# A change to a kernel

A Trainium2 kernel in raw Bass. Each change is traced through the code before it is run; then its result is given, and at the end why.

## The inputs

From the reference program:

~~~python
kernel_name = 'mk_vit_tower_postln_d2_tok_img768_r4_590d81'
~~~

The reference program's inputs, by name, type and shape:

~~~text
x: float32 [32, 96, 96, 3]
L0_tok_W_proj: float32 [768, 192]
L0_tok_b_proj: float32 [192]
L0_tok_cls_token: float32 [1, 1, 192]
L0_tok_pos_embedding: float32 [37, 192]
L0_attn_U_Q: float32 [96, 192]
L0_attn_V_Q: float32 [192, 96]
L0_attn_U_K: float32 [96, 192]
L0_attn_V_K: float32 [192, 96]
L0_attn_U_V: float32 [96, 192]
L0_attn_V_V: float32 [192, 96]
L0_attn_bias_q: float32 [192]
L0_attn_bias_k: float32 [192]
L0_attn_bias_v: float32 [192]
L0_attn_M_U: float32 [16, 64]
L0_attn_M_V: float32 [64, 16]
L0_ffn_slots: float32 [64, 192]
L0_ffn_scale: float32 [64]
L0_ffn_fc1_weight: float32 [64, 192, 768]
L0_ffn_fc1_bias: float32 [64, 768]
L0_ffn_fc2_weight: float32 [64, 768, 192]
L0_ffn_fc2_bias: float32 [64, 192]
L0_ffn_norm_weight: float32 [192]
L1_attn_Wq: float32 [192, 384]
L1_attn_Wk: float32 [192, 384]
L1_attn_Wv: float32 [192, 192]
L1_attn_lambda_p: float32 [12, 1, 1]
L1_attn_Wo: float32 [192, 192]
L1_attn_bo: float32 [192]
L1_ffn_P: float32 [8, 192, 16]
L1_ffn_C: float32 [8, 64, 16]
L1_ffn_W1: float32 [8, 64, 16, 32]
L1_ffn_b1: float32 [8, 64, 32]
L1_ffn_W2: float32 [8, 64, 32, 16]
L1_ffn_b2: float32 [8, 64, 16]
L1_ffn_G1: float32 [128, 64]
L1_ffn_g1b: float32 [64]
L1_ffn_G2: float32 [64, 192]
L1_ffn_g2b: float32 [192]
~~~

## The kernel

This version passes the check below. Parts that the changes do not touch are left out, as marked.

~~~python
from contextlib import ExitStack
import concourse.bass as bass
from concourse import mybir
B, T, D = 32, 37, 192
NPATCH = T - 1
PD = 768
PC = PD // 128
NH, HD = 12, 16
HH = NH // 2
FH = D // 2
R0 = 96
RM = 64
SLOTS = 64
# ... lines 14 to 17 left out
QB = 2 * QP
# ... lines 19 to 24 left out
SEG, SR, SM, SH, SK, SG = 8, 16, 64, 32, 4, 64
CH = SM * SH // 128
TC = 396
TP = 3 * TC
TT = 10
TZ = TT * 128
PARTS = 3
ZR = 6 * SR + PARTS
EPS = 1e-5
TINY = 1e-10
LOW = -3.0e38
WORK = 12310
def tower(nc, io):
# ... lines 38 to 41 left out
    AX = mybir.AxisListType.X
    ds = bass.ds
    def spread(ap, axis, n):
        ap = ap.unsqueeze(axis)
        shape = list(ap.shape)
        shape[axis] = n
        return ap.to_broadcast(shape)
    def nth(step, per, n):
        return step * per + n
    def settle(eng, s, value):
        eng.wait_ge(s, value)
        eng.sem_inc(s_settled, 1)
    with ExitStack() as ctx:
        def sb(name, shape, dt=f32):
            return ctx.enter_context(nc.sbuf_tensor(name, shape, dt))
        def sem(name):
            return ctx.enter_context(nc.semaphore(name))
# ... lines 59 to 62 left out
        KH, ZW = 2 * QB * HH * T, SEG * TP // 2
        W1_WORDS = SEG * SM * SH // 2
        W1_AT = PARTS * 4 * TZ // 2 + ZW + 2 * 128 + 2 * SG + D
        early = sb("early", [128, PC * QB * T + PC * D + KH + 2 * SLOTS * B])
        stream = sb("stream", [128, W1_AT + W1_WORDS])
        def tenant(home, rows, at, shape, dt=f32):
            n = 1
            for x in shape:
                n *= x
            words = n // (2 if dt == bf16 else 1)
            ap = home[0:rows, at:at + words]
            if dt != f32:
                ap = ap.bitcast(dt)
            names = "abcde"[:len(shape)]
            kw = {c: x for c, x in zip(names, shape)}
            return ap.rearrange(f"p ({' '.join(names)}) -> p {' '.join(names)}", **kw)
        class Tenants:
            def __init__(self, home, at=0):
                self.home, self.at = home, at
            def __call__(self, shape, dt=f32):
                ap = tenant(self.home, shape[0], self.at, shape[1:], dt)
                n = 1
                for x in shape[1:]:
                    n *= x
                self.at += n // (2 if dt == bf16 else 1)
                assert self.at <= self.home.shape[1], (self.at, self.home.shape)
                return ap
# ... lines 90 to 100 left out
        w1s = tenant(stream, ZR, W1_AT, [SEG, SM * SH], bf16)
# ... lines 102 to 106 left out
        gate_parts = tenant(stream, 128, 0, [PARTS, 4, TZ], bf16)
        zs = tenant(stream, ZR, PARTS * 4 * TZ // 2, [SEG, TP], bf16)
        ws = tenant(early, PARTS * 32, 0, [2 * SEG, TP], bf16)
        ident = sb("ident", [128, 128])
        hmask = sb("hmask", [FH, HH])
        bmask = sb("bmask", [FH, FH])
        rowc = sb("rowc", [128, 6, D])
# ... lines 114 to 135 left out
        b2s = w([128, PARTS, 4, 128], bf16)
        gate_sel = w([PARTS * 32, SM // 8, 128], bf16)
# ... lines 138 to 145 left out
        out1_b = sb("out1_b", [SG, 1])
# ... lines 147 to 149 left out
        work = sb("work", [128, WORK])
        w = Tenants(work)
# ... lines 152 to 166 left out
        shared = w.at
# ... lines 168 to 170 left out
        sq = attn2
# ... lines 172 to 177 left out
        xn_pair = tenant(work, 128, shared + 2 * QB * H_STRIDE + 2 * QT, [QP, 130])
        r = Tenants(stream, 2 * (TALL + SHORT + FC2 + HID))
# ... lines 180 to 185 left out
        cw = sb("cw", [128, QP, 2 * SLOTS])
        w = Tenants(work, shared)
        tall_ring = w([128, 2, GS * B])
        short_ring = w([128, 2, GS * B])
        hidden = w([128, 2, 2, HID // 2])
        hidden_t = w([128, 2, HC, 128])
        y_out = w([128, 2, D])
# ... lines 193 to 221 stand in the diff
        s_prep_pe = sem("s_prep_products")
        s_prep_dve = sem("s_prep_taken")
        s_prep_pool = sem("s_prep_powers")
        s_patches = sem("s_patches_loaded")
        s_wpatch = sem("s_patch_weights_loaded")
# ... lines 227 to 236 left out
        ATTENTION = ("q_made k_made v_made q_ready k_ready_a k_ready_v v_ready scores row_max shifted probs "
# ... lines 238 to 260 left out
        SMALL_LOADS = [
            (ident, "ident"), (hmask, "hmask"), (bmask, "bmask"), (rowc, "rowc"), (lam, "lam"),
            (v_q_t, "v_q_t"), (u_q_t, "u_q_t"), (v_k_t, "v_k_t"), (u_k, "u_k"), (v_v_t, "v_v_t"), (u_v, "u_v"),
            (m_u, "m_u"), (m_v, "m_v"), (bias_qk, "bias_qk"), (slots, "slots"), (slot_scale, "slot_scale"),
            (slot_sel, "slot_sel"), (out1_b, "out1_b")]
        SMALL = 16 * len(SMALL_LOADS)
        def pe_turn(pe, L, it, src, ready, per, past=0):
            for j in range(QP):
                pe.wait_ge(ready, nth(it, per, past * per + j + 1))
                for kc in range(2):
                    at = ((j % 2) * 2 + kc) * 128
                    mm = pe.transpose(P[0:FH, 4 + j // 2, at:at + ROWS],
                                      src[0:ROWS, j, kc * FH:(kc + 1) * FH], ident[0:ROWS, 0:ROWS])
                if j % 2:
                    mm.then_inc(L["h_turned"], 1)
        def take_turned(eng, copy, L, it, g, dst):
            eng.wait_ge(L["h_turned"], nth(it, 2, g + 1))
            src = P[0:FH, 4 + g, :].rearrange("p (j k e r) -> p j k e r", j=2, k=2, e=2)
            for j in range(2):
                copy(dst[:, :, 4 * g + 2 * j:4 * g + 2 * j + 2, 0:T], src[:, j, :, :, 0:T]).then_inc(L["h_t"], 1)
# ... lines 281 to 332 left out
        def pe_mix(pe, L, it, maps, u):
# ... lines 334 to 339 left out
            for e in range(2):
                for hp in range(HH):
                    w2 = 2 * (HD + 1)
# ... lines 343 to 346 left out
        def pe_attention(pe, L, it, maps, k_heads, after_first=None, before_turn=None, beside_mix=None):
# ... lines 348 to 361 left out
        def act_q(act, L, it, maps, which, bias, k_heads):
            for m in which:
                for mc in range(2):
                    act.wait_ge(L["q_made"], nth(it, 2 * maps, 2 * m + mc + 1))
                    act.activation(q_t[:, m, mc, :], P[0:FH, 4 * m + mc, 0:QT], ACT.Identity,
                                   bias=0.0 if bias is None else bias[:, mc:mc + 1]).then_inc(L["q_ready"], 1)
# ... lines 368 to 415 left out
        def act_attention(act, L, it, maps, after_first=None):
# ... lines 417 to 424 left out
        def dve_norm(dve, L, it, maps, u):
# ... lines 426 to 430 left out
            step = nth(it, QP * (2 if maps == 1 else 5), j * (2 if maps == 1 else 5) + 2 * m)
# ... lines 432 to 442 left out
            if m:
                dve.wait_ge(L["normed"], nth(it, U, u + 1))
                dve.tensor_tensor(attn[0:ROWS, j, :], attn[0:ROWS, j, :], attn2[0:ROWS, j % 2, :],
                                  ALU.subtract).then_inc(L["mapped"], 1)
        def dve_attention(dve, L, it, maps, between=None):
# ... lines 448 to 455 left out
        def pe_turn_rows(pe, it, src, ready, turned, bank):
            for j in range(QP):
                pe.wait_ge(ready, nth(it, QP, j + 1))
                for kc in range(2):
                    at = ((j % 2) * 2 + kc) * ROWS
# ... lines 461 to 479 left out
        def ln_scale(dve, L, it, src, dst):
            dve.wait_ge(L["rstd"], nth(it, 1, 1))
            for j in range(QP):
                dve.tensor_scalar(dst[0:ROWS, j, :], src[0:ROWS, j, :], mv[0:ROWS, j, 0:1], rstd[0:ROWS, j:j + 1],
                                  ALU.subtract, ALU.mult).then_inc(L["h_out"], 1)
        def pool_rstd(pool, L, it):
            settle(pool, L["mv"], nth(it, QP, QP))
            pool.tensor_scalar(var_e[0:ROWS, :], mv[0:ROWS, :, 1], EPS, None, ALU.add).then_inc(L["var"], 1)
# ... lines 488 to 490 left out
        w = Tenants(stream, PARTS * 4 * TZ // 2 + ZW)
        z_proj = w([FH, 2, 128])
        out1_w = w([128, 2, SG])
        out2_w = w([SG, D])
        w = Tenants(early, SEG * TP)
        score_w = w([128, SEG * SM])
        w = Tenants(work, moe_end)
# ... lines 498 to 500 left out
        out_t = tenant(combine_all[:, :, :].rearrange("p a b -> p (a b)"), SG, 0, [TP])
        y_dram = dram("y_dram", [SLOTS, B, D], f32)
        w1_dram = dram("w1_dram", [PARTS, 128, SM * SH], bf16)
        b1_dram = dram("b1_dram", [PARTS, 128, 128], bf16)
        z_dram = dram("z_dram", [PARTS, 128, TP], bf16)
# ... lines 506 to 537 left out
        s_z = sem("s_z_made")
        s_zc = sem("s_z_taken")
        s_zp = sem("s_z_split_steps")
        s_zd = sem("s_z_parts_stored")
# ... lines 542 to 548 stand in the diff
        s_t4 = sem("s_top4")
        s_rp = sem("s_top_marked")
        s_gs = sem("s_gate_steps")
        s_gate = sem("s_gates")
        s_sh = sem("s_scores_shifted")
        s_ge = sem("s_gate_exps")
        s_gt = sem("s_gates_turned")
        s_g0 = sem("s_gate_first_part")
        s_g1 = sem("s_gate_second_part")
        s_g2 = sem("s_gate_third_part")
        s_gl = sem("s_gate_rest")
        s_ws = sem("s_gate_parts_stacked")
        s_u1 = sem("s_unit_hidden")
        s_bc = sem("s_unit_gate_spread")
        s_ua = sem("s_unit_active")
        s_ug = sem("s_unit_gated")
        s_u2 = sem("s_unit_summed")
        s_ac = sem("s_segments_taken")
        s_o1 = sem("s_out1_made")
        s_ot = sem("s_out1_active")
# ... lines 569 to 583 left out
        def moe_sync(sp):
# ... lines 585 to 588 left out
            def gather(groups, at, to):
                for u in range(2):
                    sp.wait_ge(s_yd[u], 16 + 16 * (groups // 2))
                for e in range(2):
                    sp.dma_start(y2[64 * e + at:64 * e + to, :, :],
                                 y_dram.rearrange("s (p e) d -> e s p d", e=2)[e, at:to]).then_inc(s_y2, 16)
# ... lines 595 to 614 left out
            for k, part in enumerate((0, 0, 0, 1, 1, 2)):
                sp.dma_start(w1s[SR * k:SR * (k + 1), :, :], w1v[part]).then_inc(s_w1s, 16)
            b1v = b1_dram.rearrange("n (o s a) c -> n o s (a c)", o=1, s=SEG)
            for part in range(PARTS):
                sp.dma_start(w1s[6 * SR + part:6 * SR + part + 1, :, :], b1v[part]).then_inc(s_w1s, 16)
# ... lines 620 to 692 left out
        def split_pool(pool):
            def parts(rows, cols, out, base):
                src, left = split_in[0:rows, 0:cols], split_left[0:rows, 0:cols]
                pool.tensor_copy(out[:, 0, :], src).then_inc(s_split, 1)
                pool.wait_ge(s_split, base + 1)
                pool.tensor_tensor(left, src, out[:, 0, :], ALU.subtract).then_inc(s_split, 1)
                pool.wait_ge(s_split, base + 2)
                pool.tensor_copy(out[:, 1, :], left).then_inc(s_split, 1)
                pool.wait_ge(s_split, base + 3)
                pool.tensor_tensor(out[:, 2, :], left, out[:, 1, :], ALU.subtract).then_inc(s_split, 1)
                pool.wait_ge(s_split, base + 4)
# ... lines 704 to 746 left out
            def step(it, first, last):
                if not first:
                    pe.wait_ge(LO["resid"], nth(it, QP, 0))
                pe_qk(pe, L1, it, (1,), w_q1, w_k1)
                pe_v(pe, L1, it, 2, w_v1)
                def x3_taken():
                    pe.wait_ge(LO["h_t"], nth(it, QP, QP))
                pe_attention(pe, L1, it, 2, k_heads1, None if first else lambda: turn_x3(it - 1), x3_taken,
                             None if last else lambda j: combine(it + 1, j))
                if not last:
                    pe_turn(pe, L1, it + 1, h_in, L0["h_out"], QP, QUADS)
                pe_turn_rows(pe, it, attn, L1["mapped"], s_at, 6)
                if not last:
                    pe_qk(pe, L1, it + 1, (0,), w_q1, w_k1)
                for j in range(QP):
                    pe.wait_ge(s_att, nth(it, 2, j // 2 + 1))
                    for kc in range(2):
                        mm = pe.matmul(P[0:ROWS, 4 + j // 2, (j % 2) * D:(j % 2 + 1) * D], tok_t[:, j, kc, :], w_o1[:, kc, :],
                                       start=(kc == 0), stop=(kc == 1), skip_group_check=True)
                    if j % 2:
                        mm.then_inc(s_wo, 1)
# ... lines 768 to 828 left out
            def step(it, first, last):
                act_q(act, L1, it, 2, (1,), None, k_heads1)
                act_attention(act, L1, it, 2, None if first else lambda: take_x3(act, act.copy, it - 1, 0))
                if not last:
                    take_turned(act, act.copy, L1, it + 1, 0, h_t)
                take_rows(act, it, s_at, s_att, 6)
                if not last:
                    act_q(act, L1, it + 1, 2, (0,), None, k_heads1)
# ... lines 837 to 844 left out
            def step(it, first, last):
                if not last:
                    pool.wait_ge(s_mix, nth(it, QP, QP))
                    stage(it + 1)
                    pool_rstd(pool, L0, it + (QUADS + 1))
                pool_rstd(pool, LO, it)
                pool.wait_ge(LO["h_out"], nth(it, QP, QP))
                pool.tensor_tensor(h3_all[0:ROWS, ds(it * QP, QP), :], h_out[0:ROWS, :, :],
                                   spread(rowc[0:ROWS, 5, :], 1, QP), ALU.add).then_inc(s_h3, 1)
# ... lines 854 to 1082 left out
            def shares(q):
                lg = P[0:ROWS, 7, 0:QP * SLOTS].rearrange("p (j s) -> p j s", j=QP)
                lt = P[:, 7, QP * SLOTS:QP * SLOTS + QP * T].rearrange("p (j t) -> p j t", j=QP)
                dve.wait_ge(s_lg, q + 1)
                dve.wait_ge(s_lt, q + 1)
                dve.tensor_reduce(rmx[0:ROWS, 0, :], lg, AX, ALU.max).then_inc(s_cd, 1)
                dve.tensor_reduce(rmx[:, 3, :], lt, AX, ALU.max).then_inc(s_cd, 1)
                dve.wait_ge(s_cd, 11 * q + 1)
                dve.tensor_tensor(cw2[0:ROWS, :, :], lg, spread(rmx[0:ROWS, 0, :], 2, SLOTS), ALU.subtract).then_inc(s_cd, 1)
                dve.wait_ge(s_cd, 11 * q + 2)
                dve.tensor_tensor(dw2[:, :, :], lt, spread(rmx[:, 3, :], 2, T), ALU.subtract).then_inc(s_cd, 1)
# ... lines 1094 to 1181 left out
        def l0_act(act):
# ... lines 1183 to 1195 left out
            def exps(q):
                act.wait_ge(s_cd, 11 * q + 3)
                act.activation(ce[0:ROWS, :, :], cw2[0:ROWS, :, :], ACT.Exp).then_inc(s_ce, 1)
                act.wait_ge(s_cd, 11 * q + 4)
                act.activation(de[:, :, :], dw2[:, :, :], ACT.Exp).then_inc(s_ce, 1)
# ... lines 1201 to 1204 left out
            def slot_rows(q):
# ... lines 1206 to 1209 left out
                take_y(act.copy, q, 1)
            front(0)
            for q in range(QUADS):
# ... lines 1213 to 1219 left out
                if q:
                    exps(q - 1)
# ... lines 1222 to 1230 left out
            exps(QUADS - 1)
            combine_rows(QUADS - 1)
            slot_rows(QUADS - 1)
        def l0_pool(pool):
            for q in range(QUADS):
                settle(pool, L0["mv"], QP * q + QP)
                var = mv[0:ROWS, :, 1]
                pool.tensor_scalar(norms[0:ROWS, 0, :], var, EPS, None, ALU.add).then_inc(s_ms, 1)
                pool.tensor_scalar(norms[0:ROWS, 1, :], var, 1.0 + EPS, EPS * EPS, ALU.mult, ALU.add).then_inc(L0["var"], 1)
                pool.wait_ge(s_ms, 4 * q + 1)
                pool.wait_ge(L0["var"], q + 1)
                pool.tensor_tensor(norms[0:ROWS, 2:4, :], norms[0:ROWS, 0:2, :], spread(negh[0:ROWS, :], 1, 2),
                                   ALU.pow).then_inc(L0["rstd"], 1)
                pool.wait_ge(L0["rstd"], q + 1)
                pool.tensor_tensor(small[0:ROWS, 1, :], norms[0:ROWS, 3, :], norms[0:ROWS, 3, :], ALU.mult).then_inc(s_ms, 1)
                settle(pool, s_n2, QP * q + QP)
                pool.wait_ge(s_ms, 4 * q + 2)
                pool.tensor_tensor(small[0:ROWS, 2, :], small[0:ROWS, 0, :], small[0:ROWS, 1, :], ALU.mult).then_inc(s_ms, 1)
# ... lines 1249 to 1252 left out
                for j in range(QP):
                    pool.tensor_scalar(h1_all[0:ROWS, q * QP + j, :], attn[0:ROWS, j, :], mv[0:ROWS, j, 0:1],
                                       norms[0:ROWS, 2, j:j + 1], ALU.subtract, ALU.mult).then_inc(L0["h_out"], 1)
                settle(pool, s_xn, QP * q + QP)
                if q:
                    settle(pool, s_y, 2 * q)
                pool.tensor_copy(xn_pair[0:ROWS, :, 1:129].rearrange("p j (r a) -> p j r a", a=2)[:, :, :, 0],
                                 xn_q[q % 2][0:ROWS, :, 128:D]).then_inc(s_xp, 1)
        def l0_sync(sp):
            sp.dma_start(w_patch[:, :, :], io["w_patch"]).then_inc(s_wpatch, 16)
# ... lines 1263 to 1270 stand in the diff
                sp.dma_start(dst[:], io[name]).then_inc(s_small, 16)
            moe_sync_first(sp)
            for q in range(1, QUADS):
                sp.wait_ge(s_emb, 2 * q)
# ... lines 1275 to 1285 stand in the diff
            sp.dma_start(w2[:, :, :, :], io["w2"]).then_inc(s_w2, 16)
            sp.wait_ge(s_zp, SPLIT)
            sp.dma_start(z_dram.rearrange("n p t -> p n t"), z_parts[:, :, :]).then_inc(s_zd, 16)
            sp.wait_ge(s_zd, 16)
            zv = z_dram.rearrange("n (s r) t -> n r s t", r=SR)
            for k, part in enumerate((0, 1, 2, 0, 1, 0)):
                sp.dma_start(zs[SR * k:SR * (k + 1), :, :], zv[part]).then_inc(s_zs, 16)
            for n in range(3):
                if n:
                    sp.wait_ge(s_ws, n * STACKED)
                tiles = -(-(n + 1) * TC // 128)
                sp.wait_ge(s_g1, tiles)
                sp.wait_ge(s_g2, tiles)
                for part in range(PARTS):
                    for q in range(4):
# ... lines 1301 to 1310 stand in the diff
            for n, (at, cols) in enumerate(CHUNKS):
                for kc in range(2):
                    mm = pe.matmul(P[:, n, 0:cols], z_proj[:, kc, :],
# ... lines 1314 to 1445 stand in the diff
            dve.wait_ge(s_zp, 1)
            dve.tensor_tensor(z_left[:, :], z[:, 0:TP], z_parts[:, 0, :], ALU.subtract).then_inc(s_zp, 1)
            dve.wait_ge(s_zp, 2)
# ... lines 1449 to 1512 stand in the diff
                    for e in range(2):
                        b = q * QB + 2 * j + e
                        mm = pe.matmul(P[64 * e:64 * e + T, 2 + 2 * (q % 2) + j // 2, (j % 2) * D:(j % 2 + 1) * D],
                                       out_t[:, b * T:(b + 1) * T], out2_w[:, :], start=True, stop=True,
                                       skip_group_check=True)
                    if j % 2:
                        mm.then_inc(s_o2, 1)
        def last_dve(dve):
            def residual(q):
                if q >= 2:
                    dve.wait_ge(LO["h_out"], QP * (QUADS + q - 1))
                for g in range(2):
                    dve.wait_ge(s_o2, 2 * q + g + 1)
                    dve.tensor_tensor(summed[q % 2][0:ROWS, 2 * g:2 * g + 2, :],
                                      P[0:ROWS, 2 + 2 * (q % 2) + g, 0:2 * D].rearrange("p (j d) -> p j d", j=2),
                                      h3_all[0:ROWS, q * QP + 2 * g:q * QP + 2 * g + 2, :], ALU.add).then_inc(LO["resid"], 2)
# ... lines 1529 to 1681 left out
~~~

## The check

Each version is built for the chip and then run in the instruction-level simulator with its race detector on. The run must end, and the outputs must be finite and agree with the reference within bounds. A version can fail by a data race, a semaphore race, a deadlock, NaN or inf, wrong values, a read of memory that it has not written, or a refusal by the build. The simulator fills memory that was never written with NaN and refuses most reads of bytes that still belong to an earlier tile. The race detector takes semaphore waits and drains, with what follows from them, as order. Queue order serves between TensorE's matmuls and transposes, except in the row-tile case below; on another engine it does not order a compute instruction's write after an earlier compute instruction's read, whatever the distance. It also counts as data races, when nothing orders them, two engines on one PSUM bank and 32-partition quadrant, reads included; two matmuls from different row tiles of one tiling mode into one bank and quadrant; and two Pool instructions in which different Q7 cores both read or both write the same 16 partitions, the cores being counted from each operand's start partition. A wait on an engine's compute instruction covers its earlier compute instructions. Most reads of SBUF or PSUM bytes last written under another tensor's name are refused, padding included.

## Change 1, to the kernel above

~~~diff
--- before.py
+++ after.py
@@ -193,29 +193,39 @@
         moe_end = w.at
         w = Tenants(work)
         w2 = w([128, CH, SEG, 32])
+        unit_at = w.at
         act_out = w([128, 4, TC])
-        gated = tenant(work, 128, w.at, [8, TC])
-        w.at += 4 * TC
+        gated = w([128, 8, TC])
+        unit_end = w.at
         z = w([128, TZ])
-        z_left = w([128, TP])
+        mlp_out = w([128, 2, TC])
+        left_a = w([128, SEG * SM])
+        gate_t = w([128, SEG * SM])
+        top8_a = w([128, SEG, 8])
+        top4_a = w([128, SEG, 8])
+        top_e_a = w([128, SEG, SK])
+        gate_sum_a = w([128, 2, SEG])
+        w = Tenants(work, unit_at)
         z_parts = w([128, PARTS, TP], bf16)
-        mlp_out = w([128, 2, TC])
-        w = Tenants(work, CH * SEG * 32)
-        scored = w([128, 2, 2, SEG, SM + SK])
-        z_tile = w([128, 2, 128])
-        top8 = w([128, 2, SEG, 8])
-        top4 = w([128, 2, SEG, 8])
-        top_e = w([128, 2, SEG, SK])
-        gate_sum = w([128, 2, 2, SEG])
-        assert w.at <= CH * SEG * 32 + 8 * TC
+        z_left = tenant(work, 128, w.at, [TP])
+        scored_b = w([128, 2, SEG, SM + SK])
+        gate_e_b = w([128, SEG * SM])
+        gate_b = w([128, SEG * SM])
+        left_b = w([128, SEG * SM])
+        top8_b = w([128, SEG, 8])
+        top4_b = w([128, SEG, 8])
+        top_e_b = w([128, SEG, SK])
+        gate_sum_b = w([128, 2, SEG])
+        assert w.at <= unit_end
+        scored = [tenant(rowc[:, :, :].rearrange("p a d -> p (a d)"), 128, 0, [2, SEG, SM + SK]), scored_b]
+        gate_e = [tenant(cw[:, :, :].rearrange("p j s -> p (j s)"), 128, 0, [SEG * SM]), gate_e_b]
+        gate = [tenant(early, 128, SEG * TP + SEG * SM, [SEG * SM]), gate_b]
+        gate_left, top8, top4 = [left_a, left_b], [top8_a, top8_b], [top4_a, top4_b]
+        top_e, gate_sum = [top_e_a, top_e_b], [gate_sum_a, gate_sum_b]
         w = Tenants(early)
         y2 = w([128, PAIRS, D])
         x3_t = w([FH, 2, B, T])
         comb_r = w([128, QP, ROWS])
-        w = Tenants(work, CH * SEG * 32 + 8 * TC + TZ)
-        gate_e = w([128, 2, SEG * SM])
-        gate = w([128, 2, SEG * SM])
-        gate_left = w([128, 2, SEG * SM])
         P = ctx.enter_context(nc.psum_tensor("P", [128, 8, 512], f32))
         s_small = sem("s_small_loaded")
         s_psum0 = sem("s_psum_cleared")
@@ -542,7 +552,8 @@
         s_zs = sem("s_z_parts_stacked")
         s_set = sem("s_mlp_ones_set")
         s_zb = sem("s_mlp_padding_set")
-        s_zt = sem("s_z_tile")
+        s_gq = sem("s_gates_taken")
+        s_gn = sem("s_gate_exps_scaled")
         s_sc = sem("s_scores_made")
         s_sr = sem("s_scores_taken")
         s_mx = sem("s_top8")
@@ -1263,8 +1274,6 @@
             sp.dma_start(patches[:, :, :, :], io["patches"][0]).then_inc(s_patches, 16)
             sp.sem_inc(s_yt, 2)
             sp.sem_inc(LO["h_t"], QP)
-            sp.sem_inc(s_ot, 1)
-            sp.sem_inc(s_ac, 2)
             for u in range(2):
                 sp.sem_inc(s_yd[u], 16)
             for dst, name in SMALL_LOADS:
@@ -1275,11 +1284,22 @@
                 sp.dma_start(patches[:, :, :, :], io["patches"][q]).then_inc(s_patches, 16)
         CHUNKS = [(n * TC, min(TC, TOK - n * TC)) for n in range(3)]
         SPLIT = 4
-        UNITS = [(sq, hh, c, j) for sq in range(2) for hh in range(2) for c in range(CH // 2) for j in range(4)]
-        NU = len(UNITS)
+        UNITS = [(c, sq, hh, i, j) for c in range(3) for sq in range(2) for hh in range(2) for i in range(CH // 2)
+                 for j in range(4)]
+        NU = len(UNITS) // 3
         AHEAD = 2
         STACKED = 16 * 4 * PARTS
+        FIRST = 4
         PRODUCTS = [(0, 0), (0, 1), (1, 0), (0, 2), (1, 1), (2, 0)]
+        BEGINS = {4: 4, 5: 34, 6: 64, 7: NU + 4, 8: NU + 34, 9: NU + 64}
+        def beside(n, at):
+            for t, begin in BEGINS.items():
+                if n == begin + at:
+                    return t
+        def kit(t):
+            return t % 2 if t < FIRST else 0
+        def earlier(t):
+            return max(t - 1, 0) if t < FIRST else t
         def mlp_sync(sp):
             sp.wait_ge(LO["h_t"], QP + QP * QUADS)
             sp.wait_ge(s_h3, QUADS)
@@ -1301,10 +1321,8 @@
                         dst = ws[32 * part:32 * (part + 1), :, n * TC:(n + 1) * TC]
                         sp.dma_start(dst.rearrange("p (s q) t -> p q s t", q=4)[:, q],
                                      gate_parts[32 * q:32 * (q + 1), part, :, n * TC:(n + 1) * TC]).then_inc(s_ws, 16)
-        def tile_pairs(eng, step):
-            with eng.Fori(0, TT // 2 - 1) as it:
-                step(it, False)
-            step(TT // 2 - 1, True)
+        def columns(t):
+            return slice(t * 128, (t + 1) * 128)
         def mlp_pe(pe):
             pe.wait_ge(LO["h_t"], QP + QP * QUADS)
             pe.wait_ge(s_late2, 16 * 4)
@@ -1314,132 +1332,176 @@
                                    x3_t[:, kc, :, :].rearrange("p b t -> p (b t)")[:, at:at + cols],
                                    start=(kc == 0), stop=(kc == 1))
                 mm.then_inc(s_z, 1)
-            def scores(pair):
-                for u in range(2):
-                    pe.wait_ge(s_zt, nth(pair, 2, u + 1))
-                    pe.matmul(P[:, 4 + u, :], z_tile[:, u, :], score_w[:, :], start=True, stop=True).then_inc(s_sc, 1)
-            def step(it, last):
-                if not last:
-                    pe.wait_ge(s_sr, nth(it, 2, 2))
-                    scores(it + 1)
-                for u in range(2):
-                    pe.wait_ge(s_gate, nth(it, 2, u + 1))
-                    for sg in range(4):
-                        mm = pe.transpose(P[:, 6 + u, sg * 128:(sg + 1) * 128], gate[:, u, sg * 128:(sg + 1) * 128],
-                                          ident[:, :])
-                    mm.then_inc(s_gt, 1)
-            scores(0)
-            tile_pairs(pe, step)
+            def scores(t):
+                if t < FIRST:
+                    pe.wait_ge(s_zc, min(3, -(-(t + 1) * 128 // TC)))
+                    if t >= 2:
+                        pe.wait_ge(s_sr, t - 1)
+                elif t > FIRST:
+                    pe.wait_ge(s_gq, t - FIRST)
+                if t == TT - 1:
+                    pe.wait_ge(s_zb, 1)
+                pe.matmul(P[:, 4 + t % 2 if t < FIRST else 5, :], z[:, columns(t)], score_w[:, :],
+                          start=True, stop=True).then_inc(s_sc, 1)
+            def turn_gates(t):
+                if 2 <= t < FIRST:
+                    pe.wait_ge(s_gl, t - 1)
+                pe.wait_ge(s_gate, t + 1)
+                for sg in range(4):
+                    mm = pe.transpose(P[:, 6 + t % 2 if t < FIRST else 5, sg * 128:(sg + 1) * 128],
+                                      gate[kit(t)][:, sg * 128:(sg + 1) * 128], ident[:, :])
+                mm.then_inc(s_gt, 1)
+            def hidden_rows(n):
+                c, sq, hh, i, j = UNITS[n]
+                seg = 4 * sq + j
+                if n >= 3:
+                    pe.wait_ge(s_ua, n - 2)
+                pe.matmul(P[:, n % 3, 0:TC], w1s[:, seg, (hh * (CH // 2) + i) * 128:(hh * (CH // 2) + i + 1) * 128],
+                          zs[:, seg, c * TC:(c + 1) * TC], start=True, stop=True).then_inc(s_u1, 1)
+            def gate_rows(n):
+                c, sq, hh, i, j = UNITS[n]
+                if n % NU == 0:
+                    pe.wait_ge(s_ws, (c + 1) * STACKED)
+                if n >= 2:
+                    pe.wait_ge(s_ug, n - 1)
+                pe.matmul(P[:, 3 + n % 2, 0:TC], gate_sel[:, i, :], ws[:, 2 * (4 * sq + j) + hh, c * TC:(c + 1) * TC],
+                          start=True, stop=True).then_inc(s_bc, 1)
+            def last_bias(c, sq):
+                if c:
+                    pe.wait_ge(s_ac, 2 * c - 1 + sq)
+                    if sq:
+                        pe.wait_ge(s_ot, c)
+                for sg in (2 * sq, 2 * sq + 1):
+                    for k, (g, b) in enumerate(PRODUCTS):
+                        pe.matmul(P[:, 6 + sq, 0:TC], b2s[:, b, sg, :], gate_parts[:, g, sg, c * TC:(c + 1) * TC],
+                                  start=(sg == 2 * sq and k == 0), stop=False, skip_group_check=True)
+            def expert_out(n):
+                c, sq, hh, i, j = UNITS[n]
+                seg = 4 * sq + j
+                pe.wait_ge(s_ug, n + 1)
+                pe.matmul(P[32 * j:32 * j + 32, 6 + sq, 0:TC], w2[:, hh * (CH // 2) + i, seg, :], gated[:, n % 8, :],
+                          start=False, stop=(hh == 1 and i == CH // 2 - 1), skip_group_check=True).then_inc(s_u2, 1)
+            def out_hidden(c):
+                pe.wait_ge(s_ac, 2 * c + 2)
+                for sq in range(2):
+                    mm = pe.matmul(P[0:SG, 7, 0:TC], out1_w[:, sq, :], mlp_out[:, sq, :], start=(sq == 0), stop=(sq == 1))
+                mm.then_inc(s_o1, 1)
+            for t in range(FIRST):
+                scores(t)
+            for t in range(FIRST):
+                turn_gates(t)
             pe.wait_ge(s_zs, 16 * 6)
             pe.wait_ge(s_w1s, 16 * 9)
             pe.wait_ge(s_set, 1)
             pe.wait_ge(s_split, 26)
             pe.wait_ge(s_w2, 16)
-            with pe.Fori(0, 3) as it:
-                pe.wait_ge(s_ws, nth(it, STACKED, STACKED))
-                def hidden_rows(n):
-                    sq, hh, c, j = UNITS[n]
-                    seg, i = 4 * sq + j, hh * (CH // 2) + c
-                    if n == 0:
-                        pe.wait_ge(s_ot, nth(it, 1, 1))
-                    if n >= 3:
-                        pe.wait_ge(s_ua, nth(it, NU, n - 2))
-                    pe.matmul(P[:, n % 3, 0:TC], w1s[:, seg, i * 128:(i + 1) * 128], zs[:, seg, ds(it * TC, TC)],
-                              start=True, stop=True).then_inc(s_u1, 1)
-                def gate_rows(n):
-                    sq, hh, c, j = UNITS[n]
-                    seg = 4 * sq + j
-                    if n >= 3:
-                        pe.wait_ge(s_ug, nth(it, NU, n - 2))
-                    pe.matmul(P[:, 3 + n % 3, 0:TC], gate_sel[:, c, :], ws[:, 2 * seg + hh, ds(it * TC, TC)],
-                              start=True, stop=True).then_inc(s_bc, 1)
-                def last_bias(sq):
-                    pe.wait_ge(s_ac, nth(it, 2, sq + 1))
-                    for sg in (2 * sq, 2 * sq + 1):
-                        for k, (g, b) in enumerate(PRODUCTS):
-                            pe.matmul(P[:, 6 + sq, 0:TC], b2s[:, b, sg, :], gate_parts[:, g, sg, ds(it * TC, TC)],
-                                      start=(sg == 2 * sq and k == 0), stop=False, skip_group_check=True)
-                def expert_out(n):
-                    sq, hh, c, j = UNITS[n]
-                    seg, i = 4 * sq + j, hh * (CH // 2) + c
-                    pe.wait_ge(s_ug, nth(it, NU, n + 1))
-                    pe.matmul(P[32 * j:32 * j + 32, 6 + sq, 0:TC], w2[:, i, seg, :], gated[:, n % 8, :],
-                              start=False, stop=(hh == 1 and c == CH // 2 - 1), skip_group_check=True).then_inc(s_u2, 1)
-                for k in range(AHEAD):
-                    hidden_rows(k)
-                for n in range(0, NU + 4, 4):
-                    for k in range(n, min(n + 4, NU)):
-                        if k + AHEAD < NU:
-                            hidden_rows(k + AHEAD)
-                        gate_rows(k)
-                    if n in (0, NU // 2):
-                        last_bias(n // (NU // 2))
-                    if n >= 4:
-                        for k in range(n - 4, n):
-                            expert_out(k)
-                pe.wait_ge(s_ac, nth(it, 2, 4))
-                for sq in range(2):
-                    mm = pe.matmul(P[0:SG, 0, 0:TC], out1_w[:, sq, :], mlp_out[:, sq, :], start=(sq == 0), stop=(sq == 1))
-                mm.then_inc(s_o1, 1)
+            for k in range(AHEAD):
+                hidden_rows(k)
+            for n in range(0, 3 * NU + 4, 4):
+                for k in range(n, min(n + 4, 3 * NU)):
+                    if k + AHEAD < 3 * NU:
+                        hidden_rows(k + AHEAD)
+                    gate_rows(k)
+                    t = beside(k, 0)
+                    if t:
+                        scores(t)
+                    t = beside(k, 26)
+                    if t:
+                        turn_gates(t)
+                if n >= 4:
+                    c, sq, hh, i, j = UNITS[n - 4]
+                    if (hh, i) == (0, 0):
+                        last_bias(c, sq)
+                    for k in range(n - 4, n):
+                        expert_out(k)
+                if n > NU and n % NU == 12:
+                    out_hidden(n // NU - 1)
+            out_hidden(2)
         def mlp_act(act):
             act.wait_ge(LO["h_out"], QP * QUADS)
             for n, (at, cols) in enumerate(CHUNKS):
                 act.wait_ge(s_z, n + 1)
                 act.copy(z[:, at:at + cols], P[:, n, 0:cols]).then_inc(s_zc, 1)
-            act.wait_ge(s_zc, 3)
             act.wait_ge(s_h3, QUADS)
-            def stage_tiles(pair):
-                for u in range(2):
-                    act.copy(z_tile[:, u, :], z[:, ds(pair * 256 + u * 128, 128)]).then_inc(s_zt, 1)
-            def take_scores(pair):
-                for u in range(2):
-                    act.wait_ge(s_sc, nth(pair, 2, u + 1))
-                    act.copy(scored[:, u, 0, :, 0:SM], P[:, 4 + u, :].rearrange("p (s m) -> p s m", m=SM)).then_inc(s_sr, 1)
-            def step(it, last):
-                if not last:
-                    stage_tiles(it + 1)
-                for u in range(2):
-                    act.wait_ge(s_t4, nth(it, 4, 2 * u + 2))
-                    act.activation(top_e[:, u, :, :], top_e[:, u, :, :], ACT.Exp).then_inc(s_ge, 1)
-                    act.wait_ge(s_sh, nth(it, 2, u + 1))
-                    act.activation(gate_e[:, u, :], gate_e[:, u, :], ACT.Exp).then_inc(s_ge, 1)
-                if not last:
-                    act.wait_ge(s_rp, nth(it, 2, 2))
-                    take_scores(it + 1)
-                for u in range(2):
-                    act.wait_ge(s_gt, nth(it, 2, u + 1))
-                    act.copy(gate_parts[:, 0, :, ds(it * 256 + u * 128, 128)],
-                             P[:, 6 + u, :].rearrange("p (s t) -> p s t", s=4)).then_inc(s_g0, 1)
-                for u in range(2):
-                    act.wait_ge(s_gl, nth(it, 2, u + 1))
-                    act.copy(gate_parts[:, 1, :, ds(it * 256 + u * 128, 128)],
-                             gate_left[:, u, :].rearrange("p (s t) -> p s t", s=4)).then_inc(s_g1, 1)
-            stage_tiles(0)
+            def take_scores(t):
+                act.wait_ge(s_sc, t + 1)
+                if t >= 2:
+                    act.wait_ge(s_rp, earlier(t))
+                    act.wait_ge(s_sh, earlier(t))
+                elif t == 1:
+                    act.wait_ge(s_zp, SPLIT)
+                act.copy(scored[kit(t)][:, 0, :, 0:SM],
+                         P[:, 4 + t % 2 if t < FIRST else 5, :].rearrange("p (s m) -> p s m", m=SM)).then_inc(s_sr, 1)
+            def exps(t):
+                u = kit(t)
+                act.wait_ge(s_t4, 2 * t + 2)
+                act.activation(top_e[u][:, :, :], top_e[u][:, :, :], ACT.Exp).then_inc(s_ge, 1)
+                act.wait_ge(s_sh, t + 1)
+                act.activation(gate_e[u][:, :], gate_e[u][:, :], ACT.Exp).then_inc(s_ge, 1)
+            def first_part(t):
+                act.wait_ge(s_gt, t + 1)
+                act.copy(gate_parts[:, 0, :, columns(t)],
+                         P[:, 6 + t % 2, :].rearrange("p (s t) -> p s t", s=4)).then_inc(s_g0, 1)
+            def second_part(t):
+                act.wait_ge(s_gl, t + 1)
+                act.copy(gate_parts[:, 1, :, columns(t)],
+                         gate_left[kit(t)][:, :].rearrange("p (s t) -> p s t", s=4)).then_inc(s_g1, 1)
+            def take_gates(t):
+                act.wait_ge(s_gt, t + 1)
+                act.wait_ge(s_g2, t)
+                act.copy(gate_t[:, :], P[:, 5, :]).then_inc(s_gq, 1)
+            def take_sum(c, sq):
+                act.wait_ge(s_u2, c * NU + (sq + 1) * (NU // 2))
+                act.copy(mlp_out[:, sq, :], P[:, 6 + sq, 0:TC]).then_inc(s_ac, 1)
+            def out_rows(c):
+                act.wait_ge(s_o1, c + 1)
+                act.activation(out_t[:, c * TC:(c + 1) * TC], P[0:SG, 7, 0:TC], ACT.Gelu_apprx_tanh,
+                               bias=out1_b[:, 0:1]).then_inc(s_ot, 1)
             take_scores(0)
-            tile_pairs(act, step)
-            act.wait_ge(s_g2, TT)
-            with act.Fori(0, 3) as it:
-                for n in range(NU):
-                    act.wait_ge(s_u1, nth(it, NU, n + 1))
-                    if n >= 4:
-                        act.wait_ge(s_ug, nth(it, NU, n - 3))
-                    act.activation(act_out[:, n % 4, :], P[:, n % 3, 0:TC], ACT.Gelu_apprx_tanh).then_inc(s_ua, 1)
-                    if n == NU // 2 + 7:
-                        act.wait_ge(s_u2, nth(it, NU, NU // 2))
-                        act.copy(mlp_out[:, 0, :], P[:, 6, 0:TC]).then_inc(s_ac, 1)
-                act.wait_ge(s_u2, nth(it, NU, NU))
-                act.copy(mlp_out[:, 1, :], P[:, 7, 0:TC]).then_inc(s_ac, 1)
-                act.wait_ge(s_o1, nth(it, 1, 1))
-                act.activation(out_t[:, ds(it * TC, TC)], P[0:SG, 0, 0:TC], ACT.Gelu_apprx_tanh,
-                               bias=out1_b[:, 0:1]).then_inc(s_ot, 1)
+            take_scores(1)
+            exps(0)
+            exps(1)
+            take_scores(2)
+            first_part(0)
+            take_scores(3)
+            second_part(0)
+            first_part(1)
+            exps(2)
+            second_part(1)
+            exps(3)
+            for t in (2, 3):
+                first_part(t)
+                second_part(t)
+            act.wait_ge(s_g2, FIRST)
+            for n in range(3 * NU):
+                act.wait_ge(s_u1, n + 1)
+                if n >= 4:
+                    act.wait_ge(s_ug, n - 3)
+                act.activation(act_out[:, n % 4, :], P[:, n % 3, 0:TC], ACT.Gelu_apprx_tanh).then_inc(s_ua, 1)
+                if n % NU == NU // 2 + 7:
+                    take_sum(n // NU, 0)
+                if n > NU and n % NU == 7:
+                    take_sum(n // NU - 1, 1)
+                if n > NU and n % NU == 15:
+                    out_rows(n // NU - 1)
+                t = beside(n, 3)
+                if t:
+                    take_scores(t)
+                t = beside(n, 16)
+                if t:
+                    exps(t)
+                t = beside(n, 28)
+                if t:
+                    take_gates(t)
+            take_sum(2, 1)
+            out_rows(2)
         def mlp_dve(dve):
             dve.wait_ge(LO["h_out"], QP * QUADS)
             dve.memset(z[:, TOK:TZ], 0.0).then_inc(s_zb, 1)
             dve.wait_ge(LO["h_t"], QP + QP * QUADS)
             dve.wait_ge(s_h3, QUADS)
-            for u in range(2):
-                dve.memset(scored[:, u, 0, :, SM:SM + SK], LOW).then_inc(s_zb, 1)
-                dve.memset(top4[:, u, :, SK:2 * SK], LOW).then_inc(s_zb, 1)
+            dve.memset(scored[0][:, 0, :, SM:SM + SK], LOW).then_inc(s_zb, 1)
+            dve.memset(top4[0][:, :, SK:2 * SK], LOW).then_inc(s_zb, 1)
             dve.wait_ge(s_zb, 1)
             dve.wait_ge(s_zc, 3)
             dve.tensor_copy(z_parts[:, 0, :], z[:, 0:TP]).then_inc(s_zp, 1)
@@ -1449,64 +1511,139 @@
             dve.tensor_copy(z_parts[:, 1, :], z_left[:, :]).then_inc(s_zp, 1)
             dve.wait_ge(s_zp, 3)
             dve.tensor_tensor(z_parts[:, 2, :], z_left[:, :], z_parts[:, 1, :], ALU.subtract).then_inc(s_zp, 1)
+            dve.wait_ge(s_zp, SPLIT)
+            dve.memset(scored[1][:, 0, :, SM:SM + SK], LOW).then_inc(s_zb, 1)
+            dve.memset(top4[1][:, :, SK:2 * SK], LOW).then_inc(s_zb, 1)
             dve.wait_ge(s_zb, 5)
-            with dve.Fori(0, TT // 2) as it:
-                for u in range(2):
-                    settle(dve, s_sr, nth(it, 2, u + 1))
-                    for s in range(SEG):
-                        mx = dve.max(top8[:, u, s, :], scored[:, u, 0, s, 0:SM])
+            def largest(t, a, b):
+                u = kit(t)
+                if a == 0:
+                    dve.wait_ge(s_sr, t + 1)
+                    if t >= 2:
+                        dve.wait_ge(s_sh, earlier(t))
+                for s in range(a, b):
+                    mx = dve.max(top8[u][:, s, :], scored[u][:, 0, s, 0:SM])
+                if b == SEG:
                     mx.then_inc(s_mx, 1)
-                    dve.wait_ge(s_mx, nth(it, 2, u + 1))
-                    dve.tensor_copy(top4[:, u, :, 0:SK], top8[:, u, :, 0:SK]).then_inc(s_t4, 1)
-                    dve.tensor_tensor(top_e[:, u, :, :], top8[:, u, :, 0:SK], top8[:, u, :, 0:1].to_broadcast([128, SEG, SK]),
-                                      ALU.subtract).then_inc(s_t4, 1)
-                    settle(dve, s_t4, nth(it, 4, 2 * u + 1))
-                    for s in range(SEG):
-                        rp = dve.match_replace(scored[:, u, 1, s, :], top4[:, u, s, :], scored[:, u, 0, s, :], LOW)
+            def four(t):
+                u = kit(t)
+                dve.wait_ge(s_mx, t + 1)
+                dve.tensor_copy(top4[u][:, :, 0:SK], top8[u][:, :, 0:SK]).then_inc(s_t4, 1)
+                dve.tensor_tensor(top_e[u][:, :, :], top8[u][:, :, 0:SK], top8[u][:, :, 0:1].to_broadcast([128, SEG, SK]),
+                                  ALU.subtract).then_inc(s_t4, 1)
+            def mark(t, a, b):
+                u = kit(t)
+                if a == 0:
+                    dve.wait_ge(s_t4, 2 * t + 1)
+                for s in range(a, b):
+                    rp = dve.match_replace(scored[u][:, 1, s, :], top4[u][:, s, :], scored[u][:, 0, s, :], LOW)
+                if b == SEG:
                     rp.then_inc(s_rp, 1)
-                for u in range(2):
-                    dve.wait_ge(s_ge, nth(it, 4, 2 * u + 1))
-                    dve.tensor_reduce(gate_sum[:, u, 0, :], top_e[:, u, :, :], AX, ALU.add).then_inc(s_gs, 1)
-                    dve.wait_ge(s_gs, nth(it, 6, 3 * u + 1))
-                    dve.reciprocal(gate_sum[:, u, 1, :], gate_sum[:, u, 0, :]).then_inc(s_gs, 1)
-                    dve.wait_ge(s_ge, nth(it, 4, 2 * u + 2))
-                    dve.wait_ge(s_rp, nth(it, 2, u + 1))
-                    g = gate[:, u, :].rearrange("p (s m) -> p s m", m=SM)
-                    dve.scalar_tensor_tensor(g, scored[:, u, 1, :, 0:SM], LOW,
-                                             gate_e[:, u, :].rearrange("p (s m) -> p s m", m=SM),
-                                             ALU.is_equal, ALU.mult).then_inc(s_gs, 1)
-                    dve.wait_ge(s_gs, nth(it, 6, 3 * u + 3))
-                    dve.tensor_tensor(g, g, spread(gate_sum[:, u, 1, :], 2, SM), ALU.mult).then_inc(s_gate, 1)
-                for u in range(2):
-                    dve.wait_ge(s_g0, nth(it, 2, u + 1))
-                    dve.tensor_tensor(gate_left[:, u, :].rearrange("p (s t) -> p s t", s=4),
-                                      P[:, 6 + u, :].rearrange("p (s t) -> p s t", s=4),
-                                      gate_parts[:, 0, :, ds(it * 256 + u * 128, 128)], ALU.subtract).then_inc(s_gl, 1)
-            with dve.Fori(0, 3) as it:
-                for n in range(NU):
-                    dve.wait_ge(s_ua, nth(it, NU, n + 1))
-                    dve.wait_ge(s_bc, nth(it, NU, n + 1))
-                    if n >= 8:
-                        dve.wait_ge(s_u2, nth(it, NU, n - 7))
-                    dve.tensor_tensor(gated[:, n % 8, :], act_out[:, n % 4, :], P[:, 3 + n % 3, 0:TC],
-                                      ALU.mult).then_inc(s_ug, 1)
+            def shares(t):
+                u = kit(t)
+                dve.wait_ge(s_ge, 2 * t + 1)
+                dve.tensor_reduce(gate_sum[u][:, 0, :], top_e[u][:, :, :], AX, ALU.add).then_inc(s_gs, 1)
+                dve.wait_ge(s_gs, 2 * t + 1)
+                dve.reciprocal(gate_sum[u][:, 1, :], gate_sum[u][:, 0, :]).then_inc(s_gs, 1)
+            def select(t):
+                u = kit(t)
+                dve.wait_ge(s_gn, t + 1)
+                dve.wait_ge(s_rp, t + 1)
+                if t >= 2:
+                    dve.wait_ge(s_gt, earlier(t))
+                dve.scalar_tensor_tensor(gate[u][:, :].rearrange("p (s m) -> p s m", m=SM), scored[u][:, 1, :, 0:SM], LOW,
+                                         gate_e[u][:, :].rearrange("p (s m) -> p s m", m=SM),
+                                         ALU.is_equal, ALU.mult).then_inc(s_gate, 1)
+            def rest(t):
+                dve.wait_ge(s_g0, t + 1)
+                if t >= 2:
+                    dve.wait_ge(s_g2, t - 1)
+                dve.tensor_tensor(gate_left[kit(t)][:, :].rearrange("p (s t) -> p s t", s=4),
+                                  P[:, 6 + t % 2, :].rearrange("p (s t) -> p s t", s=4),
+                                  gate_parts[:, 0, :, columns(t)], ALU.subtract).then_inc(s_gl, 1)
+            for t in (0, 2):
+                for u in (t, t + 1):
+                    largest(u, 0, SEG)
+                    four(u)
+                    mark(u, 0, SEG)
+                for u in (t, t + 1):
+                    shares(u)
+                for u in (t, t + 1):
+                    select(u)
+                for u in (t, t + 1):
+                    rest(u)
+            for n in range(3 * NU):
+                dve.wait_ge(s_ua, n + 1)
+                dve.wait_ge(s_bc, n + 1)
+                if n >= 8:
+                    dve.wait_ge(s_u2, n - 7)
+                dve.tensor_tensor(gated[:, n % 8, :], act_out[:, n % 4, :], P[:, 3 + n % 2, 0:TC],
+                                  ALU.mult).then_inc(s_ug, 1)
+                for k in range(4):
+                    t = beside(n, 5 + k)
+                    if t:
+                        largest(t, 2 * k, 2 * k + 2)
+                t = beside(n, 9)
+                if t:
+                    four(t)
+                for k in range(8):
+                    t = beside(n, 11 + k)
+                    if t:
+                        mark(t, k, k + 1)
+                t = beside(n, 20)
+                if t:
+                    shares(t)
+                t = beside(n, 24)
+                if t:
+                    select(t)
         def mlp_pool(pool):
             pool.wait_ge(s_zd, 16)
-            with pool.Fori(0, TT // 2) as it:
-                for u in range(2):
-                    pool.wait_ge(s_mx, nth(it, 2, u + 1))
-                    pool.tensor_tensor(gate_e[:, u, :].rearrange("p (s m) -> p s m", m=SM), scored[:, u, 0, :, 0:SM],
-                                       top8[:, u, :, 0:1].to_broadcast([128, SEG, SM]), ALU.subtract).then_inc(s_sh, 1)
-                for u in range(2):
-                    pool.wait_ge(s_g1, nth(it, 2, u + 1))
-                    at = ds(it * 256 + u * 128, 128)
-                    pool.tensor_tensor(gate_parts[:, 2, :, at], gate_left[:, u, :].rearrange("p (s t) -> p s t", s=4),
-                                       gate_parts[:, 1, :, at], ALU.subtract).then_inc(s_g2, 1)
+            def shifted_scores(t):
+                u = kit(t)
+                pool.wait_ge(s_mx, t + 1)
+                if t >= 2:
+                    pool.wait_ge(s_gate, earlier(t))
+                pool.tensor_tensor(gate_e[u][:, :].rearrange("p (s m) -> p s m", m=SM), scored[u][:, 0, :, 0:SM],
+                                   top8[u][:, :, 0:1].to_broadcast([128, SEG, SM]), ALU.subtract).then_inc(s_sh, 1)
+            def scaled(t):
+                u = kit(t)
+                pool.wait_ge(s_gs, 2 * t + 2)
+                pool.wait_ge(s_ge, 2 * t + 2)
+                pool.tensor_tensor(gate_e[u][:, :].rearrange("p (s m) -> p s m", m=SM),
+                                   gate_e[u][:, :].rearrange("p (s m) -> p s m", m=SM),
+                                   spread(gate_sum[u][:, 1, :], 2, SM), ALU.mult).then_inc(s_gn, 1)
+            def third_part(t):
+                pool.wait_ge(s_g1, t + 1)
+                if t >= FIRST:
+                    pool.wait_ge(s_gl, t + 1)
+                pool.tensor_tensor(gate_parts[:, 2, :, columns(t)], gate_left[kit(t)][:, :].rearrange("p (s t) -> p s t", s=4),
+                                   gate_parts[:, 1, :, columns(t)], ALU.subtract).then_inc(s_g2, 1)
+            def parts(t):
+                g = gate_t[:, :].rearrange("p (s t) -> p s t", s=4)
+                pool.wait_ge(s_gq, t + 1 - FIRST)
+                pool.tensor_copy(gate_parts[:, 0, :, columns(t)], g).then_inc(s_g0, 1)
+                pool.wait_ge(s_g0, t + 1)
+                left = gate_left[kit(t)][:, :].rearrange("p (s t) -> p s t", s=4)
+                pool.tensor_tensor(left, g, gate_parts[:, 0, :, columns(t)], ALU.subtract).then_inc(s_gl, 1)
+                pool.wait_ge(s_gl, t + 1)
+                pool.tensor_copy(gate_parts[:, 1, :, columns(t)], left).then_inc(s_g1, 1)
+                third_part(t)
+            for t in (0, 2):
+                for u in (t, t + 1):
+                    shifted_scores(u)
+                for u in (t, t + 1):
+                    scaled(u)
+                for u in (t, t + 1):
+                    third_part(u)
+            for t in range(FIRST, TT):
+                shifted_scores(t)
+                scaled(t)
+                parts(t)
         summed, normed = (attn, xn), (h_out, h_in)
         def last_pe(pe):
             for q in range(QUADS):
                 if q == 0:
-                    pe.wait_ge(s_ot, 4)
+                    pe.wait_ge(s_ot, 3)
                 if q >= 2:
                     pe.wait_ge(LO["resid"], QP * (QUADS + q - 1))
                 for j in range(QP):
~~~

### Trace

1. The diff, hunk by hunk.
 - Layout: `work` is repacked (`act_out`, `gated`, `z`, `mlp_out`, kit A and kit B buffers). `scored[0]` moves into `rowc`, `gate_e[0]` into `cw`, `gate[0]` into `early`.
 - Semaphores: `s_zt` is replaced by `s_gq` and `s_gn`. The early `sem_inc` on `s_ot` and `s_ac` are removed.
 - Constants: `UNITS` gains c and `NU = len(UNITS) // 3`. `BEGINS`, `beside`, `kit` and `earlier` are new.
 - PE: loops are unrolled. Tiles 0-3 use banks 4-7, and later tiles use bank 5 beside the units. Units use banks 0-2 (hidden), 3-4 (gates), 6-7 (sums) and 7 (out hidden).
 - ACT: a hand-written order for tiles 0-3, then 384 units with tile work between them.
 - DVE: `largest/four/mark/shares/select/rest`, in pairs and then, all but `rest`, spread over units.
 - Pool: `shifted_scores/scaled/third_part` in pairs, then `parts` for tiles 4-9.
 - `last_pe` waits `s_ot` 3 in place of 4.

2. Space in `work`, in words.
 - CH = 16, so w2 ends at 4096, `act_out` at 5680, `gated` at 8848, z at 10128, `mlp_out` at 10920, `left_a` at 11432, `gate_t` at 11944, and the small ones at 12120. WORK is 12310, so this fits.
 - Kit B: `z_parts` 4096-5878, `scored_b` to 6966, `gate_e_b` 7478, `gate_b` 7990, `left_b` 8502, small ones to 8678, which is at most 8848.
 - `gate[0]` in `early` spans 10016-10528, after `score_w`. `scored[0]` takes 1088 words of the 1152 in `rowc`.

3. Does kit B collide with `z_left` (5878-7066)? ACT's `take_scores(1)` has `act.wait_ge(s_zp, SPLIT)`, and the DVE memsets of `scored[1]` follow `dve.wait_ge(s_zp, SPLIT)`. Closed.
 Does `gated` collide with kit B? ACT has `act.wait_ge(s_g2, FIRST)` before unit 0, and DVE waits for `s_ua`. Closed.
 Any readers of `rowc` in the final phase would be in left-out lines, so nothing is claimed there.

4. Semaphores with two producers: `s_g0` and `s_g1` get ACT increments and then Pool's, while `s_gl` gets DVE's and then Pool's. Pool's first is in `parts(4)`, behind `s_gq` >= 1, and `take_gates(4)` comes after ACT's wait for `s_g2` 4. The handover is ordered.

5. PSUM.
 - `scores(2)` on bank 4 waits `s_sr` 1, and `scores(3)` on bank 5 waits `s_sr` 2.
 - `turn_gates(2)` waits `s_gl` 1, which follows `s_g0` 1, so both readers of bank 6 are done.
 - `scores(5)` waits `s_gq` 1, after bank 5 is copied.
 - `out_hidden(0)`, at n = 140, waits `s_ac` 2. `last_bias(1, 1)`, at n = 196, waits `s_ot` 1.
 These close.

6. Now the start, tiles 0-3, run on four queues. An engine does not pass a wait that is unmet, so program order matters for progress.
 - PE: `scores(0)` to `scores(3)`, needing `s_sr` 1 and 2, then `turn_gates(0..3)`.
 - ACT: `take_scores(0)`, `take_scores(1)`, `exps(0)`, `exps(1)`, `take_scores(2)`, `first_part(0)`, `take_scores(3)`, `second_part(0)`, `first_part(1)`, `exps(2)`, `second_part(1)`, `exps(3)`.
 - DVE: tiles 0 and 1 through `rest`, then tiles 2 and 3.
 - Pool: `shifted_scores(0)`, `(1)`, `scaled(0)`, `(1)`, `third_part(0)`, `(1)`, then `shifted_scores(2)`, `(3)`, and so on.

7. First trips. `s_sr` reaches 2, DVE brings `s_mx` to 2, `s_t4` to 4 and `s_rp` to 2, and Pool brings `s_sh` to 2. `exps(0)` and `exps(1)` bring `s_ge` to 4. DVE's `shares` brings `s_gs` to 4, Pool's `scaled` brings `s_gn` to 2, and `select` brings `s_gate` to 2. PE turns both tiles, so `s_gt` is 2.
 ACT's `take_scores(2)` needs `s_rp` 1 and `s_sh` 1, both met. `first_part(0)` gives `s_g0` 1. `take_scores(3)` needs `s_rp` 2 and `s_sh` 2, both met, so `s_sr` is 4. DVE's `rest(0)` gives `s_gl` 1, and ACT's `second_part(0)` gives `s_g1` 1. Pool's `third_part(0)` passes with `s_g2` 1. ACT's `first_part(1)` gives `s_g0` 2, and DVE's `rest(1)` gives `s_gl` 2.

8. Where does each engine stand next?
 - Pool is in `third_part(1)`: `pool.wait_ge(s_g1, t + 1)`, so `s_g1` >= 2, with the value at 1.
 - ACT is in `exps(2)`. `act.wait_ge(s_t4, 2 * t + 2)` needs 6. DVE's `largest(2)` has `s_sr` 3 and `s_sh` 1, and `four(2)` gives `s_t4` 6, so the first exp runs. Then `act.wait_ge(s_sh, t + 1)` needs `s_sh` >= 3, with the value at 2.
 - The only increment of `s_sh` is in `shifted_scores`. The third one is `shifted_scores(2)`, which Pool issues after `third_part(1)`.
 - The second increment of `s_g1` is ACT's `second_part(1)`, issued after `exps(2)`. Pool's own increments of `s_g1` lie in `parts(4)` and later, behind the same wait.
 So ACT waits for Pool and Pool waits for ACT.

9. Can another increment break the ring? The printed sync code adds nothing to `s_sh` or `s_g1`, and the diff adds no starting credit; it only removes credits for `s_ot` and `s_ac`. Left-out lines came with the passing version, where `s_g1` and `s_sh` counted exactly one per tile: a spare credit would have weakened `pool.wait_ge(s_g1, nth(it, 2, u + 1))`. No schedule changes the two queue orders.
 DVE stops too: `largest(3)` waits for `s_sh` 3 through `earlier(3)` = 3. PE stops at `turn_gates(2)`, waiting for `s_gate` 3.

10. Reuse on DVE up to that point: `mark(2)` rewrites `scored[0][:, 1]`, read by `select(0)`. DVE's `rest(0)` waited for `s_g0` 1, which follows `s_gt` 1 and `s_gate` 1. `largest(2)` rewrites `top8_a` behind `s_sh` 1, and `four(0)` is covered by `s_ge` 1. No race is met earlier.

11. Remaining places. In the units, `select(4)` at n = 28 needs `s_u2` 21, while `expert_out` has issued 24. `take_sum(0, 0)` after unit 71 needs `s_u2` 64, issued in block 64. The second chunk needs 7 gate tiles, and tile 6 is taken at unit 92. These would progress, but are not reached.

12. Weighing: sizes, banks and two-producer semaphores close. The ring `exps(2)` (needs `s_sh` 3) to `third_part(1)` (needs `s_g1` 2) to `second_part(1)` (behind `exps(2)`) is certain on every schedule and comes before the units. The forecast is that the kernel stops there, with ACT and Pool waiting on each other.

Verdict before the run: it deadlocks (chance of passing: 2 in 100).

### Result

The version deadlocked.

~~~text
DeadlockException: Deadlock detected!
simulate(): machine quiescent with 24 timeline(s) still parked — deadlock:
  core 0 I-10741: parked on SemWait { wait: SyncWait { sync_type: semaphore, id: 240, ant_name: Some("s_gate_second_part"), wait_mode: sem_ge_imm, wait_value: Some(2), wait_reg: None }, receive_overhead_ns: 35 }
  core 0 I-262: parked on SemWait { wait: SyncWait { sync_type: semaphore, id: 240, ant_name: Some("s_gate_second_part"), wait_mode: sem_ge_imm, wait_value: Some(4), wait_reg: None }, receive_overhead_ns: 0 }
  core 0 I-2746: parked on SemWait { wait: SyncWait { sync_type: semaphore, id: 235, ant_name: Some("s_gates"), wait_mode: sem_ge_imm, wait_value: Some(3), wait_reg: None }, receive_overhead_ns: 29 }
  core 0 I-6766: parked on SemWait { wait: SyncWait { sync_type: semaphore, id: 237, ant_name: Some("s_gate_exps"), wait_mode: sem_ge_imm, wait_value: Some(7), wait_reg: None }, receive_overhead_ns: 7 }
[cut]
~~~

## Trying a fix

Step 8 found this ring. `s_gate_second_part` >= 2 is Pool in `third_part(1)`, and >= 4 is SP; `s_gates` >= 3 and `s_gate_exps` >= 7 fit `turn_gates(2)` and `shares(3)`. The message is cut before ACT's `s_sh` wait. `second_part(1)` must precede `exps(2)`.

~~~diff
--- before.py
+++ after.py
@@ -1467,6 +1467,6 @@
             second_part(0)
             first_part(1)
+            second_part(1)
             exps(2)
-            second_part(1)
             exps(3)
             for t in (2, 3):
~~~

`second_part(1)` needs only `s_gl` 2, which `rest(1)` supplies after `first_part(1)`. Pool then passes `third_part(1)` and issues `shifted_scores(2)` and `(3)`, so `exps(2)` and `exps(3)` get `s_sh` 3 and 4. No count or buffer changes. The units, never reached before, recount without a ring. The remaining risk is the new homes in `work`, `rowc`, `cw` and `early`, whose other users stand in left-out lines. Chance of passing: 77 in 100.

The patched version passed the check.

The run confirms that the ring was the fault and that no second fault lay behind it in the simulator; the patched version was not run on a chip. The patch cures the fault. It gives up no overlap of `exps(2)` with `rest(1)`: the first exp waits for `s_t4` 6, which `four(2)` supplies, and DVE issues `four(2)` after `rest(1)`. "must precede" is too strong: Pool could instead issue `shifted_scores(2)` before `third_part(1)`. Not every other user of the new homes is left out: Pool's `step` reads `rowc`.

## Why change 1 failed

The deciding rule is from the code: each queue meets its waits in program order, and here two orders form a cycle. Before the change, `step` on ACT had both `second_part` copies of a pair before the exps of the next pair, and Pool finished the pair's third parts before the next shift. A chip would hang too: the Trainium skill's page on debugging hangs lists unsatisfiable semaphore waits as a cause (not run).

The trace in hindsight. The forecast was right, and step 8 decided it with the true ring.

Step 9 is false in "`largest(3)` waits for `s_sh` 3 through `earlier(3)` = 3". `earlier(t)` gives `max(t - 1, 0)` here, so `earlier(3)` is 2, already met. DVE goes on through `shares(2)`, whose `s_ge` 5 the first exp of `exps(2)` supplies, and stops at `shares(3)`.

Step 9's claim of no spare credit rested partly on left-out lines; the result settles it. Step 3 left any later readers of `rowc` open; the patched version passed, so in the simulator none met a fault. Step 11's finding that the units would progress is borne out as well.

To carry over. When per-tile steps of a software pipeline are regrouped by hand on several engines, write each engine's issue order side by side and follow each wait to the position of its increment in the other queue. Check especially a step for the next pair of tiles placed before the last step of the present pair.
